# A change to a kernel

A Trainium2 kernel in raw Bass. Each change is traced through the code before it is run; then its result is given, and at the end why.

## The inputs

From the reference program:

~~~python
kernel_name = 'mk_xattn_seq_d4_seqx_r8_344c4d'
~~~

The reference program's inputs, by name, type and shape:

~~~text
x: float32 [128, 64, 128]
ctx_2048: float32 [128, 64, 256]
mask_S_fk1: float32 [64]
mask_S_fk0: float32 [64]
L0_xattn_Wq: float32 [128, 1024]
L0_xattn_Wk: float32 [256, 1024]
L0_xattn_Wv: float32 [256, 1024]
L0_xattn_Wo: float32 [1024, 128]
L0_xattn_bo: float32 [128]
L0_xattn_token_indices_A: int32 [2]
L0_xattn_token_indices_B: int32 [2]
L1_xattn_wq: float32 [128, 128]
L1_xattn_wk: float32 [256, 32]
L1_xattn_wv: float32 [256, 32]
L1_xattn_wo: float32 [128, 128]
L1_xattn_norm_w: float32 [128]
L2_xattn_wq: float32 [128, 128]
L2_xattn_wk: float32 [256, 32]
L2_xattn_wv: float32 [256, 32]
L2_xattn_wo: float32 [128, 128]
L2_xattn_norm_w: float32 [128]
L3_xattn_wq: float32 [128, 128]
L3_xattn_wk: float32 [256, 32]
L3_xattn_wv: float32 [256, 32]
L3_xattn_wo: float32 [128, 128]
L3_xattn_norm_w: float32 [128]
~~~

## The kernel

This version passes the check below.

~~~python
from contextlib import ExitStack
import numpy as np
import concourse.bass as bass
from concourse import mybir
ALU = mybir.AluOpType
ACT = mybir.ActivationFunctionType
F32 = mybir.dt.float32
BF16 = mybir.dt.bfloat16
I32 = mybir.dt.int32
AX = mybir.AxisListType.X
B, S, C, CT = 128, 64, 128, 256
G = 4
T = G * S
NG = B // G
NP = G // 2
NS = 3
NC = 3
NK = 3
NV = 3
NVB = 5
NK3 = 3
EPS = 1e-5
SCALE8 = float(np.float32(1.0) / np.sqrt(8).astype(np.float32))
CUBE = 0.375
PERIOD = 49.059999999999704
PE_TIME = {
    "cT": {0: (0,)},
    "k": {0: (12.98, 18.65, 23.14, 43.68)},
    "v": {0: (32.53, 40.51, 45.03, 55.41)},
    "k3": {0: (62.78,)},
    "v3": {0: (88.3,)},
    "xT": {0: (60.47,)},
    "q0": {0: (74.93, 76.4, 79.76, 79.3)},
    "s": {0: (87.5, 84.62), 1: (123.91, 123.39), 2: (158.56, 158.34), 3: (197.05, 196.54)},
    "t": {0: (103.15, 101.88, 103.76, 102.13),
          1: (141.75, 146.62, 140.92, 147.12),
          2: (179.62, 181.95, 180.42, 181.76),
          3: (221.32, 215.61, 218.39, 211.66)},
    "pv0": {0: (106.06, 106.79)},
    "wo0": {0: (111.43,)},
    "xt": {1: (114.43,), 2: (152.99,), 3: (190.43,)},
    "q": {1: (120.7,), 2: (154.97,), 3: (192.8,)},
    "pv": {1: (149.89,), 2: (185.99,), 3: (222.09,)},
    "wo": {1: (152.03,), 2: (187.67,), 3: (225.66,)},
}
ACT_TIME = {
    "cT": {0: (1.81,)},
    "k": {0: (10.6, 20.07, 23.55, 45.85)},
    "v": {0: (36, 42.66, 46.13, 57.45)},
    "k3": {0: (64.77,)},
    "v3": {0: (88.42,)},
    "xT": {0: (63.96,)},
    "q0": {0: (79, 79.5, 80.81, 79.73)},
    "exp": {0: (89.49, 94.53, 99.22, 94.43),
            1: (132.07, 136.78, 127.8, 131.63),
            2: (161.67, 172.56, 161.29, 169.87),
            3: (210.29, 206.64, 203.49, 205.52)},
    "et": {0: (102.77, 102.15, 103.74, 102.61),
           1: (142.78, 147.69, 142.08, 148.09),
           2: (180.61, 185.8, 180.73, 185.51),
           3: (219.52, 216.48, 216.9, 216.12)},
    "pv0": {0: (107.75, 108.68)},
    "x2": {1: (115.55,), 2: (153.48,), 3: (189.61,)},
    "xt": {1: (117.44,), 2: (153.34,), 3: (190.81,)},
    "q": {1: (120.19,), 2: (156.01,), 3: (196.02,)},
    "pv": {1: (149.34,), 2: (185.91,), 3: (223.43,)},
}
DVE_TIME = {
    "max": {0: (88.68, 89.46, 85.23, 85.02),
            1: (126.87, 129.87, 122.56, 125.91),
            2: (161.48, 164.32, 159.39, 164.82),
            3: (199.66, 199.76, 196.55, 199.14)},
    "sub": {0: (89.29, 92.14, 89.2, 92.13),
            1: (128.61, 131.02, 124.6, 126.27),
            2: (162.23, 167.99, 161.55, 166.66),
            3: (202.27, 203.32, 202.25, 203.01)},
    "sum": {0: (93, 96.54, 99.15, 97.07),
            1: (131.6, 138.45, 129.7, 131.58),
            2: (167.1, 175.32, 166.89, 170.42),
            3: (213.54, 209.34, 204.94, 208.39)},
    "rcp": {0: (95.72, 97.87, 101.39, 98.07),
            1: (135.01, 138.9, 130.69, 141.67),
            2: (172.92, 176.12, 167.47, 175.3),
            3: (215.66, 211.41, 207.49, 208.57)},
    "wo0": {0: (116.85,)},
    "ssq": {1: (117.85,), 2: (155.71,), 3: (192.61,)},
    "ms": {1: (121.3,), 2: (157.35,), 3: (194.1,)},
    "wo": {1: (151.63,), 2: (189.03,), 3: (227.73,)},
}
POOL_TIME = {
    "xb": {0: (65.79,)},
    "nrm": {0: (97.82, 98.76, 102.99, 99.91),
            1: (136.49, 142.23, 132.46, 143.07),
            2: (173.83, 175.61, 169.51, 174.51),
            3: (215.59, 209.69, 202.58, 209.52)},
}
SP_TIME = {
    "cT": {0: (98.8,)},
    "kr": {1: (77.48,), 2: (83.46,), 3: (96.16,)},
    "xT": {0: (132.03,)},
    "st": {0: (233.76,)},
}
ON_ACT = ("xT", "q0", "pv0", "xt", "q", "pv", "cT", "k", "v", "v3", "k3")
ON_DVE = ("wo0", "wo")
def steps(table):
    timed = [(g * PERIOD + slot, kind, g, l, u) for g in range(NG) for kind, layers in table.items()
             for l, slots in layers.items() for u, slot in enumerate(slots)]
    return [st for _, *st in sorted(timed)]
PE_ORDER, ACT_ORDER, DVE_ORDER, POOL_ORDER = (
    [tuple(st) for st in steps(table)] for table in (PE_TIME, ACT_TIME, DVE_TIME, POOL_TIME))
SP_ORDER = [tuple(st) for st in steps(SP_TIME)]
class Signal:
    def __init__(self, ctx, nc, name, events, inc=1):
        self.name, self.sem = name, ctx.enter_context(nc.semaphore(name))
        self.value = {ev: inc * (i + 1) for i, ev in enumerate(events)}
class Engine:
    def __init__(self, e):
        self.e, self.met = e, {}
    def wait_ge(self, signal, *events):
        v = max(signal.value[ev] for ev in events)
        if self.met.get(signal.name, 0) < v:
            self.met[signal.name] = v
            self.e.wait_ge(signal.sem, v)
def xattn_kernel(nc, t):
    with ExitStack() as ctx:
        def sb(name, shape, dt=F32):
            return ctx.enter_context(nc.sbuf_tensor(name, shape, dt))
        def of(order, *kinds):
            return [st for st in order if st[0] in kinds]
        def signal(name, events, inc=1):
            return Signal(ctx, nc, name, events, inc)
        banks = [ctx.enter_context(nc.psum_tensor(f"bank{i}", [128, 512], F32)) for i in range(8)]
        ident = sb("ident", [128, 128])
        wq0 = sb("wq0", [128, 1024])
        wk0 = sb("wk0", [128, 2, 1024])
        wv0 = sb("wv0", [128, 2, 1024])
        wo0 = sb("wo0", [128, 8, 128])
        bo = sb("bo", [128, C])
        nw = sb("nw", [128, 3])
        wqs = sb("wqs", [128, 3, 128])
        wks = sb("wks", [128, 2, 3, 32])
        wvs = sb("wvs", [128, 2, 3, 32])
        wos = sb("wos", [128, 3, 128])
        BV = sb("BV", [128, 128], BF16)
        BI = sb("BI", [128, 512], BF16)
        xin = [sb(f"xin{s}", [128, NP, C]) for s in range(NS)]
        xN = [sb(f"xN{s}", [128, NP, C]) for s in range(NS)]
        xT = [sb(f"xT{s}", [128, T]) for s in range(NS)]
        inv = [sb(f"inv{s}", [128, NP]) for s in range(NS)]
        nt = [sb(f"nt{s}", [128, 4, NP]) for s in range(NS)]
        QT = [sb(f"QT{s}", [128, 8, T]) for s in range(NS)]
        E = [[sb(f"E{s}_{u}", [128, 512]) for u in range(4)] for s in range(NS)]
        stat = [[sb(f"st{s}_{u}", [128, 24]) for u in range(4)] for s in range(NS)]
        cin = [sb(f"cin{i}", [128, NP, CT]) for i in range(3)]
        cT = [sb(f"cT{i}", [128, 2, T]) for i in range(NC)]
        VB = [sb(f"VB{i}", [128, G, 6 * 48]) for i in range(NVB)]
        K3 = [sb(f"K3{i}", [96, T]) for i in range(NK3)]
        KB = [[sb(f"KB{l}_{i}", [128, 4 * T]) for i in range(2)] for l in range(3)]
        KT = [sb(f"KT{i}", [128, 8, T]) for i in range(NK)]
        V = [sb(f"V{i}", [128, NP, 1024]) for i in range(NV)]
        x_r = t["x"].rearrange("(n p b) s c -> n (b s) p c", p=NP, b=2)
        c_r = t["ctx_2048"].rearrange("(n p b) s c -> n (b s) p c", p=NP, b=2)
        o_r = t["out"].rearrange("(n p b) s c -> n (b s) p c", p=NP, b=2)
        def heads(ap):
            return ap.rearrange("p (h k) -> p h k", k=64)
        def wide(ap):
            return ap.rearrange("p (h a) -> p h a", a=1).to_broadcast([128, 8, 64])
        bank_of, before = {}, {}
        for n, st in enumerate(of(PE_ORDER, "s")):
            bank_of[st] = banks[2 * (n % 2):2 * (n % 2) + 2]
            before[st] = of(PE_ORDER, "s")[n - 2:n - 1] if n >= 2 else []
        held, n = [None] * 4, 0
        for st in of(PE_ORDER, *ON_ACT, *ON_DVE, "t"):
            at = [(n + i) % 4 for i in range(2 if st[0] == "pv0" else 1)]
            n += len(at)
            before[st] = [held[i] for i in at if held[i]]
            bank_of[st] = [banks[4 + i] for i in at] if st[0] == "pv0" else banks[4 + at[0]]
            for i in at:
                held[i] = st
        l_ident = signal("l_ident", ["ident"], 16)
        l_wq, l_wk, l_wv = (signal(n, [n], 16) for n in ("l_wq", "l_wk", "l_wv"))
        l_sm = signal("l_sm", range(17), 16)
        l_b = signal("l_b", range(5), 16)
        l_bias = signal("l_bias", range(24), 16)
        l_x = [signal(f"l_x{s}", range(s, NG, NS), 16) for s in range(NS)]
        l_c = [signal(f"l_c{i}", range(i, NG, 3), 16) for i in range(3)]
        s_o = [signal(f"s_o{s}", range(s, NG, NS), 16) for s in range(NS)]
        l_kb = [[signal(f"l_kb{l}_{i}", [(g, n) for g in range(i, NG, 2) for n in range(16)], 16) for i in range(2)]
                for l in range(3)]
        g_zero = signal("g_zero", ["BV", "BI", "KB", *range(NVB)])
        g_xb = signal("g_xb", of(POOL_ORDER, "xb"))
        g_nrm = signal("g_nrm", of(POOL_ORDER, "nrm"))
        d_setup = signal("d_setup", range(40))
        d_w = signal("d_w", range(3))
        p_ev = signal("p_ev", of(PE_ORDER, *ON_ACT, *ON_DVE))
        p_s = signal("p_s", of(PE_ORDER, "s"))
        p_t = signal("p_t", of(PE_ORDER, "t"))
        a_ev = signal("a_ev", of(ACT_ORDER, *ON_ACT))
        a_x2 = signal("a_x2", of(ACT_ORDER, "x2"))
        a_exp = signal("a_exp", of(ACT_ORDER, "exp"))
        a_et = signal("a_et", of(ACT_ORDER, "et"))
        d_ev = signal("d_ev", of(DVE_ORDER, *ON_DVE))
        d_inv = signal("d_inv", [(*st[1:], i) for st in of(DVE_ORDER, "ms") for i in range(10)])
        d_ssq = signal("d_ssq", of(DVE_ORDER, "ssq"))
        d_max = signal("d_max", of(DVE_ORDER, "max"))
        d_sub = signal("d_sub", of(DVE_ORDER, "sub"))
        d_sum = signal("d_sum", of(DVE_ORDER, "sum"))
        d_rcp = signal("d_rcp", of(DVE_ORDER, "rcp"))
        scratch = QT[-1][0:1, :, :].rearrange("p j n -> p (j n)")
        at = [0]
        def tmp(words, pattern=None, dt=F32, **dims):
            ap = scratch[:, at[0]:at[0] + words]
            at[0] += words
            ap = ap if dt == F32 else ap.bitcast(dt)
            return ap.rearrange(pattern, **dims) if pattern else ap
        idx, idf, neg, iota = tmp(4, dt=I32), tmp(4), tmp(4), tmp(64)
        mk = tmp(128, "p (k n) -> p k n", k=2)
        eq = tmp(256, "p (k n) -> p k n", k=4)
        inn = tmp(192, "p (k n) -> p k n", k=3)
        vv = tmp(128, "p (k n) -> p k n", k=2)
        vb = tmp(192, "p (i k n) -> p i k n", dt=BF16, i=3, k=2)
        vrow = tmp(384, "p (i k b n) -> p i k b n", dt=BF16, i=3, k=2, b=2)
        irow = tmp(512, "p (k j n) -> p k j n", dt=BF16, k=2, j=8)
        def sync_program(e):
            w = Engine(e)
            e.dma_start(ident[:, :], t["c_ident"]).then_inc(l_ident.sem, 16)
            e.dma_start(xin[0][:, :, :], x_r[0]).then_inc(l_x[0].sem, 16)
            e.dma_start(cin[0][:, :, :], c_r[0]).then_inc(l_c[0].sem, 16)
            e.dma_start(wq0[:, :], t["L0_xattn_Wq"]).then_inc(l_wq.sem, 16)
            e.dma_start(wk0[:, :, :], t["L0_xattn_Wk"].rearrange("(k p) n -> p k n", p=128)).then_inc(l_wk.sem, 16)
            e.dma_start(wv0[:, :, :], t["L0_xattn_Wv"].rearrange("(k p) n -> p k n", p=128)).then_inc(l_wv.sem, 16)
            for l in range(3):
                n = f"L{l + 1}_xattn_"
                e.dma_start(wqs[:, l, :], t[n + "wq"]).then_inc(l_sm.sem, 16)
                e.dma_start(wks[:, :, l, :], t[n + "wk"].rearrange("(k p) n -> p k n", p=128)).then_inc(l_sm.sem, 16)
                e.dma_start(wvs[:, :, l, :], t[n + "wv"].rearrange("(k p) n -> p k n", p=128)).then_inc(l_sm.sem, 16)
                e.dma_start(wos[:, l, :], t[n + "wo"]).then_inc(l_sm.sem, 16)
                e.dma_start(nw[:, l:l + 1], t[n + "norm_w"].rearrange("(c a) -> c a", a=1)).then_inc(l_sm.sem, 16)
            row = t["L0_xattn_bo"]
            e.dma_start(bo[:, :], bass.AP(row.tensor, row.offset, [[0, 128], [1, C]])).then_inc(l_sm.sem, 16)
            e.dma_start(wo0[:, :, :], t["L0_xattn_Wo"].rearrange("(j p) n -> p j n", p=128)).then_inc(l_sm.sem, 16)
            for s in range(1, NS):
                e.dma_start(xin[s][:, :, :], x_r[s]).then_inc(l_x[s].sem, 16)
            for i in range(1, 3):
                e.dma_start(cin[i][:, :, :], c_r[i]).then_inc(l_c[i].sem, 16)
            e.dma_start(idx[:, 0:2], t["L0_xattn_token_indices_A"].rearrange("(a n) -> a n", a=1)).then_inc(l_b.sem, 16)
            e.dma_start(idx[:, 2:4], t["L0_xattn_token_indices_B"].rearrange("(a n) -> a n", a=1)).then_inc(l_b.sem, 16)
            e.dma_start(iota[:, :], t["c_iota"]).then_inc(l_b.sem, 16)
            e.dma_start(mk[:, 0, :], t["mask_S_fk1"].rearrange("(a n) -> a n", a=1)).then_inc(l_b.sem, 16)
            e.dma_start(mk[:, 1, :], t["mask_S_fk0"].rearrange("(a n) -> a n", a=1)).then_inc(l_b.sem, 16)
            w.wait_ge(d_setup, setup_steps - 1)
            w.wait_ge(g_zero, "BI")
            for half in range(2):
                for k in range(2):
                    for i in range(3):
                        r = 64 * half + 3 * k + i
                        e.dma_start(BV[r:r + 1, :], vrow[:, i, k, :, :].rearrange("a b n -> a (b n)")
                                    ).then_inc(l_bias.sem, 16)
                        e.dma_start(BI[r:r + 1, :], irow[:, k, :, :].rearrange("a b n -> a (b n)")
                                    ).then_inc(l_bias.sem, 16)
            for kind, g, l, u in SP_ORDER:
                s = g % NS
                if kind == "xT" and g + NS < NG:
                    w.wait_ge(d_ev, ("wo0", g, 0, 0))
                    e.dma_start(xin[s][:, :, :], x_r[g + NS]).then_inc(l_x[s].sem, 16)
                elif kind == "cT" and g + 3 < NG:
                    w.wait_ge(p_ev, ("cT", g, 0, 0))
                    e.dma_start(cin[g % 3][:, :, :], c_r[g + 3]).then_inc(l_c[g % 3].sem, 16)
                elif kind == "kr":
                    w.wait_ge(a_ev, ("k3", g, 0, 0))
                    w.wait_ge(g_zero, "KB")
                    if g >= 2:
                        w.wait_ge(p_s, ("s", g - 2, l, 0), ("s", g - 2, l, 1))
                    for r in range(4):
                        for i in range(4):
                            to, src = 32 * r + 8 * i, 32 * (l - 1) + 8 * i
                            e.dma_start(KB[l - 1][g % 2][to:to + 8, T * i:T * i + T], K3[g % NK3][src:src + 8, :]
                                        ).then_inc(l_kb[l - 1][g % 2].sem, 16)
                elif kind == "st":
                    w.wait_ge(d_ev, ("wo", g, 3, 0))
                    e.dma_start(o_r[g], xN[s][:, :, :]).then_inc(s_o[s].sem, 16)
            for g in range(NG - NS, NG):
                w.wait_ge(s_o[g % NS], g)
        def gpsimd_program(e):
            w = Engine(e)
            e.memset(BV[:, :], 0.0).then_inc(g_zero.sem, 1)
            e.memset(BI[:, :], 0.0).then_inc(g_zero.sem, 1)
            for l in range(3):
                for i in range(2):
                    m = e.memset(KB[l][i][:, :], 0.0)
            m.then_inc(g_zero.sem, 1)
            for i in range(NVB):
                e.memset(VB[i][:, :, :], 0.0).then_inc(g_zero.sem, 1)
            w.wait_ge(l_sm, 16)
            for kind, g, l, u in POOL_ORDER:
                s = g % NS
                if kind == "xb":
                    w.wait_ge(p_ev, ("xT", g, 0, 0))
                    e.tensor_tensor(xin[s][:, :, :], xin[s][:, :, :],
                                    bo[:, :].rearrange("p (a c) -> p a c", a=1).to_broadcast([128, NP, C]), ALU.add
                                    ).then_inc(g_xb.sem, 1)
                elif kind == "nrm":
                    E3 = heads(E[s][u][:, :])
                    w.wait_ge(d_rcp, ("rcp", g, l, u))
                    e.tensor_tensor(E3, E3, wide(stat[s][u][:, 16:24]), ALU.mult).then_inc(g_nrm.sem, 1)
        def tensor_program(e):
            w = Engine(e)
            def to_rows(bank, lo, src, st):
                m = e.transpose(bank[:, lo:lo + 128], src, ident[:, :])
                if st:
                    m.then_inc(p_ev.sem, 1)
            w.wait_ge(l_ident, "ident")
            for st in PE_ORDER:
                kind, g, l, u = st
                s, bank = g % NS, bank_of[st]
                for old in before[st]:
                    if kind == "s":
                        w.wait_ge(d_sub, ("sub", *old[1:3], 2 * old[3]), ("sub", *old[1:3], 2 * old[3] + 1))
                    elif old[0] == "t":
                        w.wait_ge(a_et, ("et", *old[1:]))
                    elif old[0] in ON_ACT:
                        w.wait_ge(a_ev, old)
                    else:
                        w.wait_ge(d_ev, old)
                cTg, KTg, Vg, VBg = cT[g % NC], KT[g % NK], V[g % NV], VB[g % NVB]
                if kind == "cT":
                    w.wait_ge(l_c[g % 3], g)
                    for k in range(2):
                        for p in range(NP):
                            to_rows(bank, T * k + 128 * p, cin[g % 3][:, p, 128 * k:128 * k + 128],
                                    k == 1 and p == NP - 1)
                elif kind == "k":
                    w.wait_ge(a_ev, ("cT", g, 0, 0))
                    w.wait_ge(l_wk, "l_wk")
                    for jj in range(2):
                        j = 2 * u + jj
                        for k in range(2):
                            m = e.matmul(bank[:, T * jj:T * jj + T], wk0[:, k, 128 * j:128 * j + 128], cTg[:, k, :],
                                         start=(k == 0), stop=(k == 1))
                    m.then_inc(p_ev.sem, 1)
                elif kind == "v":
                    w.wait_ge(a_ev, ("cT", g, 0, 0))
                    w.wait_ge(l_wv, "l_wv")
                    p, half = u // 2, u % 2
                    for k in range(2):
                        m = e.matmul(bank[:, :], cTg[:, k, 128 * p:128 * p + 128],
                                     wv0[:, k, 512 * half:512 * half + 512], start=(k == 0), stop=(k == 1))
                    m.then_inc(p_ev.sem, 1)
                elif kind == "v3":
                    w.wait_ge(a_ev, ("cT", g, 0, 0))
                    w.wait_ge(l_sm, 16)
                    for p in range(NP):
                        for k in range(2):
                            m = e.matmul(bank[:, 96 * p:96 * p + 96], cTg[:, k, 128 * p:128 * p + 128],
                                         wvs[:, k, :, :].rearrange("p l n -> p (l n)"), start=(k == 0), stop=(k == 1))
                    m.then_inc(p_ev.sem, 1)
                elif kind == "k3":
                    w.wait_ge(a_ev, ("cT", g, 0, 0))
                    w.wait_ge(l_sm, 16)
                    for k in range(2):
                        m = e.matmul(bank[0:96, 0:T], wks[:, k, :, :].rearrange("p l n -> p (l n)"), cTg[:, k, :],
                                     start=(k == 0), stop=(k == 1))
                    m.then_inc(p_ev.sem, 1)
                elif kind == "xT":
                    w.wait_ge(l_x[s], g)
                    for p in range(NP):
                        to_rows(bank, 128 * p, xin[s][:, p, :], p == NP - 1)
                elif kind == "q0":
                    w.wait_ge(a_ev, ("xT", g, 0, 0))
                    w.wait_ge(l_wq, "l_wq")
                    for jj in range(2):
                        j = 2 * u + jj
                        m = e.matmul(bank[:, T * jj:T * jj + T], wq0[:, 128 * j:128 * j + 128], xT[s][:, :],
                                     start=True, stop=True)
                    m.then_inc(p_ev.sem, 1)
                elif kind == "s" and l == 0:
                    w.wait_ge(l_bias, 23)
                    for b2 in range(2):
                        for h2 in range(2):
                            lo = 64 * h2
                            e.matmul(bank[h2][64 * b2:64 * b2 + 64, :], BV[lo:lo + 64, 64 * b2:64 * b2 + 64],
                                     BI[lo:lo + 64, :], start=True, stop=False, skip_group_check=True)
                    w.wait_ge(a_ev, *[("q0", g, 0, i) for i in range(4)])
                    w.wait_ge(a_ev, *[("k", g, 0, i) for i in range(4)])
                    for jj in range(4):
                        for b2 in range(2):
                            for par in range(2):
                                for h2 in range(2):
                                    lo, n, j, c = 64 * h2, 128 * u + 64 * b2, 2 * jj + par, 128 * jj + 64 * b2
                                    m = e.matmul(bank[h2][64 * par:64 * par + 64, c:c + 64],
                                                 QT[s][lo:lo + 64, j, n:n + 64], KTg[lo:lo + 64, j, n:n + 64],
                                                 start=False, stop=True, skip_group_check=True)
                    m.then_inc(p_s.sem, 1)
                elif kind == "s":
                    w.wait_ge(a_ev, ("q", g, l, 0))
                    w.wait_ge(l_kb[l - 1][g % 2], (g, 15))
                    for p in range(NP):
                        for b2 in range(2):
                            for i in range(2):
                                lo, b = 32 * (2 * u + i), 2 * p + b2
                                m = e.matmul(bank[i][64 * b2:64 * b2 + 64, 256 * p:256 * p + 256],
                                             QT[s][lo:lo + 32, 0, 64 * b:64 * b + 64],
                                             KB[l - 1][g % 2][lo:lo + 32, :].rearrange(
                                                 "p (g n) -> p g n", g=4)[:, :, 64 * b:64 * b + 64],
                                             start=True, stop=True)
                    m.then_inc(p_s.sem, 1)
                elif kind == "t":
                    w.wait_ge(g_nrm, ("nrm", g, l, u))
                    for k in range(4):
                        m = e.transpose(bank[:, 128 * k:128 * k + 128], E[s][u][:, 128 * k:128 * k + 128], ident[:, :])
                    m.then_inc(p_t.sem, 1)
                elif kind == "pv0":
                    w.wait_ge(a_et, ("et", g, 0, 2 * u), ("et", g, 0, 2 * u + 1))
                    w.wait_ge(a_ev, ("v", g, 0, 2 * u), ("v", g, 0, 2 * u + 1))
                    for j in range(8):
                        for h2 in range(2):
                            for b2 in range(2):
                                lo, h = 64 * b2, 2 * j + h2
                                m = e.matmul(bank[b2][64 * h2:64 * h2 + 64, 64 * j:64 * j + 64],
                                             Vg[lo:lo + 64, u, 64 * h:64 * h + 64],
                                             E[s][2 * u + h2][lo:lo + 64, 64 * j:64 * j + 64], start=True, stop=True)
                    m.then_inc(p_ev.sem, 1)
                elif kind == "wo0":
                    w.wait_ge(l_sm, 16)
                    w.wait_ge(a_ev, ("pv0", g, 0, 0), ("pv0", g, 0, 1))
                    for p in range(NP):
                        for j in range(8):
                            m = e.matmul(bank[:, 128 * p:128 * p + 128], QT[s][:, j, 128 * p:128 * p + 128],
                                         wo0[:, j, :], start=(j == 0), stop=(j == 7))
                    m.then_inc(p_ev.sem, 1)
                elif kind == "q":
                    w.wait_ge(a_ev, ("xt", g, l, 0))
                    w.wait_ge(d_w, 2)
                    m = e.matmul(bank[:, 0:T], wqs[:, l - 1, :], xT[s][:, :], start=True, stop=True)
                    m.then_inc(p_ev.sem, 1)
                elif kind == "xt":
                    w.wait_ge(d_ev, ("wo0" if l == 1 else "wo", g, l - 1, 0))
                    for p in range(NP):
                        to_rows(bank, 128 * p, xN[s][:, p, :], p == NP - 1)
                elif kind == "pv":
                    w.wait_ge(a_et, *[("et", g, l, i) for i in range(4)])
                    w.wait_ge(a_ev, ("v3", g, 0, 0))
                    for b in range(G):
                        for gp in range(2):
                            for r in range(4):
                                n, c = 256 * (b // 2) + 128 * gp + 64 * (b % 2), 96 * (l - 1) + 32 * gp
                                m = e.matmul(bank[32 * r:32 * r + 32, 64 * b:64 * b + 64], VBg[:, b, c:c + 32],
                                             E[s][r][:, n:n + 64], start=(gp == 0), stop=(gp == 1))
                    m.then_inc(p_ev.sem, 1)
                elif kind == "wo":
                    w.wait_ge(a_ev, ("pv", g, l, 0))
                    for p in range(NP):
                        m = e.matmul(bank[:, 128 * p:128 * p + 128], QT[s][:, 1, 128 * p:128 * p + 128],
                                     wos[:, l - 1, :], start=True, stop=True)
                    m.then_inc(p_ev.sem, 1)
        def scalar_program(e):
            w = Engine(e)
            for st in ACT_ORDER:
                kind, g, l, u = st
                s, bank = g % NS, bank_of.get(st)
                if kind == "cT":
                    w.wait_ge(p_ev, st)
                    if g >= NC:
                        w.wait_ge(p_ev, ("v3", g - NC, 0, 0), ("k3", g - NC, 0, 0), *[(k, g - NC, 0, i) for k in "kv" for i in range(4)])
                    e.copy(cT[g % NC][:, :, :].rearrange("p k n -> p (k n)"), bank[:, :]).then_inc(a_ev.sem, 1)
                elif kind == "k":
                    w.wait_ge(p_ev, st)
                    if g >= NK:
                        w.wait_ge(p_s, ("s", g - NK, 0, 0), ("s", g - NK, 0, 1))
                    e.copy(KT[g % NK][:, 2 * u:2 * u + 2, :].rearrange("p j n -> p (j n)"), bank[:, :]
                           ).then_inc(a_ev.sem, 1)
                elif kind == "v":
                    w.wait_ge(p_ev, st)
                    if g >= NV:
                        w.wait_ge(p_ev, ("pv0", g - NV, 0, 0), ("pv0", g - NV, 0, 1))
                    e.copy(V[g % NV][:, u // 2, 512 * (u % 2):512 * (u % 2) + 512], bank[:, :]).then_inc(a_ev.sem, 1)
                elif kind == "v3":
                    w.wait_ge(p_ev, st)
                    w.wait_ge(g_zero, NVB - 1)
                    if g >= NVB:
                        w.wait_ge(p_ev, ("pv", g - NVB, 3, 0))
                    for g2 in range(2):
                        for b2 in range(2):
                            m = e.copy(
                                VB[g % NVB][64 * g2:64 * g2 + 64, :, :].rearrange(
                                    "q (p b) (i c) -> q p b i c", b=2, c=48)[:, :, b2, :, 8 * g2:8 * g2 + 8],
                                bank[64 * b2:64 * b2 + 64, 0:96 * NP].rearrange(
                                    "q (p i g d) -> q p i g d", p=NP, i=6, g=2)[:, :, :, g2, :])
                    m.then_inc(a_ev.sem, 1)
                elif kind == "k3":
                    w.wait_ge(p_ev, st)
                    if g >= NK3:
                        for i in range(3):
                            w.wait_ge(l_kb[i][(g - NK3) % 2], (g - NK3, 15))
                    e.copy(K3[g % NK3][:, :], bank[0:96, 0:T]).then_inc(a_ev.sem, 1)
                elif kind == "xT":
                    w.wait_ge(p_ev, st)
                    if g >= NS:
                        w.wait_ge(p_ev, ("q", g - NS, 3, 0))
                    e.copy(xT[s][:, :], bank[:, 0:T]).then_inc(a_ev.sem, 1)
                elif kind == "q0":
                    w.wait_ge(p_ev, st)
                    w.wait_ge(l_bias, 23)
                    if g >= NS:
                        w.wait_ge(p_ev, ("wo", g - NS, 3, 0))
                        w.wait_ge(d_ssq, ("ssq", g - NS, 3, 0))
                    e.mul(QT[s][:, 2 * u:2 * u + 2, :].rearrange("p j n -> p (j n)"), bank[:, :], 0.125
                          ).then_inc(a_ev.sem, 1)
                elif kind == "exp":
                    w.wait_ge(d_sub, ("sub", g, l, u))
                    if l == 0:
                        e.activation(E[s][u][:, :], E[s][u][:, :], ACT.Exp, scale=1.0).then_inc(a_exp.sem, 1)
                    else:
                        w.wait_ge(d_inv, (g, l, 0, 9))
                        for p in range(NP):
                            m = e.activation(E[s][u][:, 256 * p:256 * p + 256], E[s][u][:, 256 * p:256 * p + 256],
                                             ACT.Exp, scale=inv[s][:, p:p + 1])
                        m.then_inc(a_exp.sem, 1)
                elif kind == "et":
                    w.wait_ge(p_t, ("t", g, l, u))
                    e.copy(E[s][u][:, :], bank_of["t", g, l, u][:, :]).then_inc(a_et.sem, 1)
                elif kind == "pv0":
                    w.wait_ge(p_ev, st)
                    for b2 in range(2):
                        n = 128 * u + 64 * b2
                        m = e.copy(QT[s][:, :, n:n + 64], bank[b2][:, :].rearrange("p (j n) -> p j n", j=8))
                    m.then_inc(a_ev.sem, 1)
                elif kind == "x2":
                    w.wait_ge(d_ev, ("wo0" if l == 1 else "wo", g, l - 1, 0))
                    if l == 1:
                        w.wait_ge(p_ev, ("wo0", g, 0, 0))
                    else:
                        w.wait_ge(d_ssq, ("ssq", g, l - 1, 0))
                    e.activation(QT[s][:, 2, :], xN[s][:, :, :].rearrange("p k c -> p (k c)"), ACT.Square
                                 ).then_inc(a_x2.sem, 1)
                elif kind == "xt":
                    w.wait_ge(p_ev, st)
                    w.wait_ge(p_ev, *([("q0", g, 0, i) for i in range(4)] if l == 1 else [("q", g, l - 1, 0)]))
                    e.copy(xT[s][:, :], bank[:, 0:T]).then_inc(a_ev.sem, 1)
                elif kind == "q":
                    w.wait_ge(p_ev, st)
                    e.copy(QT[s][:, 0, :], bank[:, 0:T]).then_inc(a_ev.sem, 1)
                elif kind == "pv":
                    w.wait_ge(p_ev, st)
                    e.copy(QT[s][:, 1, :], bank[:, 0:T]).then_inc(a_ev.sem, 1)
        def vector_setup(e, w):
            n = [0]
            def then(m):
                m.then_inc(d_setup.sem, 1)
                e.wait_ge(d_setup.sem, n[0] + 1)
                n[0] += 1
            w.wait_ge(l_b, 4)
            then(e.tensor_copy(idf[:, :], idx[:, :]))
            then(e.tensor_scalar(neg[:, :], idf[:, :], 0.0, 64.0, ALU.is_lt, ALU.mult))
            then(e.tensor_tensor(idf[:, :], idf[:, :], neg[:, :], ALU.add))
            for i in range(4):
                then(e.tensor_scalar(eq[:, i, :], iota[:, :], idf[:, i:i + 1], None, ALU.is_equal))
            then(e.tensor_tensor(inn[:, 0, :], eq[:, 0, :], eq[:, 1, :], ALU.max))
            then(e.tensor_tensor(inn[:, 1, :], eq[:, 2, :], eq[:, 3, :], ALU.max))
            then(e.tensor_tensor(inn[:, 2, :], inn[:, 0, :], inn[:, 1, :], ALU.mult))
            then(e.tensor_tensor(inn[:, 0, :], inn[:, 0, :], inn[:, 2, :], ALU.subtract))
            for i in range(8):
                then(e.tensor_copy(irow[:, :, i, :], inn[:, 0:2, :]))
            then(e.tensor_scalar(mk[:, :, :], mk[:, :, :], -1.0, 1.0, ALU.mult, ALU.add))
            then(e.tensor_scalar(vv[:, :, :], mk[:, :, :], -20.0, None, ALU.mult))
            for i in range(3):
                then(e.tensor_copy(vb[:, i, :, :], vv[:, :, :]))
                if i < 2:
                    then(e.tensor_tensor(vv[:, :, :], vv[:, :, :], vb[:, i, :, :], ALU.subtract))
            for b in range(2):
                then(e.tensor_copy(vrow[:, :, :, b, :], vb[:, :, :, :]))
            w.wait_ge(l_sm, 16)
            for l in range(3):
                e.tensor_scalar(wqs[:, l, :], wqs[:, l, :], nw[:, l:l + 1], CUBE * CUBE * SCALE8, ALU.mult, ALU.mult
                                ).then_inc(d_w.sem, 1)
            return n[0]
        setup_steps = 28
        def vector_program(e):
            w = Engine(e)
            assert vector_setup(e, w) == setup_steps
            w.wait_ge(l_ident, "ident")
            for st in DVE_ORDER:
                kind, g, l, u = st
                s, bank = g % NS, bank_of.get(st)
                if kind == "max":
                    w.wait_ge(p_s, ("s", g, l, u // 2))
                    if g >= NS and l == 0:
                        w.wait_ge(g_nrm, ("nrm", g - NS, 3, u))
                    e.tensor_reduce(stat[s][u][:, 0:8], heads(bank_of["s", g, l, u // 2][u % 2][:, :]), AX, ALU.max
                                    ).then_inc(d_max.sem, 1)
                elif kind == "sub":
                    w.wait_ge(d_max, ("max", g, l, u))
                    if g >= NS and l == 0:
                        w.wait_ge(p_ev, ("pv", g - NS, 3, 0))
                    e.tensor_tensor(heads(E[s][u][:, :]), heads(bank_of["s", g, l, u // 2][u % 2][:, :]), wide(stat[s][u][:, 0:8]),
                                    ALU.subtract).then_inc(d_sub.sem, 1)
                elif kind == "sum":
                    w.wait_ge(a_exp, ("exp", g, l, u))
                    e.tensor_reduce(stat[s][u][:, 8:16], heads(E[s][u][:, :]), AX, ALU.add).then_inc(d_sum.sem, 1)
                elif kind == "rcp":
                    w.wait_ge(d_sum, ("sum", g, l, u))
                    e.reciprocal(stat[s][u][:, 16:24], stat[s][u][:, 8:16]).then_inc(d_rcp.sem, 1)
                elif kind == "wo0":
                    w.wait_ge(p_ev, st)
                    w.wait_ge(g_xb, ("xb", g, 0, 0))
                    if g >= NS:
                        w.wait_ge(s_o[s], g - NS)
                    e.tensor_tensor(xN[s][:, :, :].rearrange("p k c -> p (k c)"), bank[:, 0:T],
                                    xin[s][:, :, :].rearrange("p k c -> p (k c)"), ALU.add).then_inc(d_ev.sem, 1)
                elif kind == "wo":
                    w.wait_ge(p_ev, st)
                    x_all = xN[s][:, :, :].rearrange("p k c -> p (k c)")
                    e.tensor_tensor(x_all, bank[:, 0:T], x_all, ALU.add).then_inc(d_ev.sem, 1)
                elif kind == "ssq":
                    w.wait_ge(a_x2, ("x2", g, l, 0))
                    if l == 1 and g >= NS:
                        w.wait_ge(d_inv, (g - NS, 3, 0, 9))
                    e.tensor_reduce(nt[s][:, 0, :], QT[s][:, 2, :].rearrange("p (k c) -> p k c", k=NP), AX, ALU.add
                                    ).then_inc(d_ssq.sem, 1)
                elif kind == "ms":
                    v, y, h, x = (nt[s][:, k, :] for k in range(4))
                    w.wait_ge(d_ssq, ("ssq", g, l, 0))
                    e.tensor_scalar(v, v, 1.0 / C, EPS, ALU.mult, ALU.add).then_inc(d_inv.sem, 1)
                    w.wait_ge(d_inv, (g, l, 0, 0))
                    e.tensor_scalar(y.bitcast(I32), v.bitcast(I32), -0.5, float(0x5F3759DF), ALU.mult, ALU.add
                                    ).then_inc(d_inv.sem, 1)
                    for i, scale, out in ((1, 1.0, y), (5, CUBE * CUBE, inv[s][:, :])):
                        w.wait_ge(d_inv, (g, l, 0, i))
                        e.tensor_tensor(x, y, y, ALU.mult).then_inc(d_inv.sem, 1)
                        w.wait_ge(d_inv, (g, l, 0, i + 1))
                        e.scalar_tensor_tensor(out=h, in0=x, scalar=scale, in1=v, op0=ALU.mult, op1=ALU.mult
                                               ).then_inc(d_inv.sem, 1)
                        w.wait_ge(d_inv, (g, l, 0, i + 2))
                        e.scalar_tensor_tensor(out=x, in0=h, scalar=-10.0 / 3.0, in1=h, op0=ALU.add, op1=ALU.mult
                                               ).then_inc(d_inv.sem, 1)
                        w.wait_ge(d_inv, (g, l, 0, i + 3))
                        e.scalar_tensor_tensor(out=out, in0=x, scalar=5.0, in1=y, op0=ALU.add, op1=ALU.mult
                                               ).then_inc(d_inv.sem, 1)
        block = ctx.enter_context(nc.Block())
        @block.sync
        def _(e):
            sync_program(e)
        @block.tensor
        def _(e):
            tensor_program(e)
        @block.scalar
        def _(e):
            scalar_program(e)
        @block.vector
        def _(e):
            vector_program(e)
        @block.gpsimd
        def _(e):
            gpsimd_program(e)
_INS = ["x", "ctx_2048", "mask_S_fk1", "mask_S_fk0", "L0_xattn_Wq", "L0_xattn_Wk", "L0_xattn_Wv", "L0_xattn_Wo",
        "L0_xattn_bo", "L0_xattn_token_indices_A", "L0_xattn_token_indices_B"] + [
    f"L{l}_xattn_{n}" for l in (1, 2, 3) for n in ("wq", "wk", "wv", "wo", "norm_w")]
def kernel(**inputs):
    import concourse.bacc as _bacc
    from concourse.bass_utils import run_bass_kernel_spmd as _run
    nc = _bacc.Bacc("TRN2", target_bir_lowering=False, num_devices=1)
    arrays, args = {}, {}
    def give(name, a):
        arrays[f"in_{name}"] = a
        args[name] = nc.dram_tensor(f"in_{name}", a.shape, mybir.dt.from_np(a.dtype), kind="ExternalInput").ap()
    for name in _INS:
        a = np.asarray(inputs[name])
        if name.endswith("_wq"):
            a = a.reshape(C, 4, 4, 8).transpose(0, 2, 1, 3).reshape(C, C)
        elif name.endswith("_wo"):
            a = a.reshape(4, 4, 8, C).transpose(1, 0, 2, 3).reshape(C, C)
        give(name, np.ascontiguousarray(a))
    rows = np.arange(128)
    give("c_ident", np.eye(128, dtype=np.float32))
    give("c_iota", np.arange(64, dtype=np.float32)[None, :])
    args["out"] = nc.dram_tensor("out_0", (B, S, C), F32, kind="ExternalOutput").ap()
    xattn_kernel(nc, args)
    r = _run(nc, [arrays], core_ids=[0])
    return r.results[0]["out_0"]
~~~

## The check

Each version is built for the chip and then run in the instruction-level simulator with its race detector on. The run must end, and the outputs must be finite and agree with the reference within bounds. A version can fail by a data race, a semaphore race, a deadlock, NaN or inf, wrong values, a read of memory that it has not written, or a refusal by the build. The simulator fills memory that was never written with NaN and refuses most reads of bytes that still belong to an earlier tile. The race detector takes semaphore waits and drains, with what follows from them, as order. Queue order serves between TensorE's matmuls and transposes, except in the row-tile case below; on another engine it does not order a compute instruction's write after an earlier compute instruction's read, whatever the distance. It also counts as data races, when nothing orders them, two engines on one PSUM bank and 32-partition quadrant, reads included; two matmuls from different row tiles of one tiling mode into one bank and quadrant; and two Pool instructions in which different Q7 cores both read or both write the same 16 partitions, the cores being counted from each operand's start partition. A wait on an engine's compute instruction covers its earlier compute instructions. Most reads of SBUF or PSUM bytes last written under another tensor's name are refused, padding included.

## Change 1, to the kernel above

~~~diff
--- before.py
+++ after.py
@@ -84,11 +84,11 @@
             3: (215.66, 211.41, 207.49, 208.57)},
     "wo0": {0: (116.85,)},
     "ssq": {1: (117.85,), 2: (155.71,), 3: (192.61,)},
-    "ms": {1: (121.3,), 2: (157.35,), 3: (194.1,)},
     "wo": {1: (151.63,), 2: (189.03,), 3: (227.73,)},
 }
 POOL_TIME = {
     "xb": {0: (65.79,)},
+    "ms": {1: (121.3,), 2: (157.35,), 3: (194.1,)},
     "nrm": {0: (97.82, 98.76, 102.99, 99.91),
             1: (136.49, 142.23, 132.46, 143.07),
             2: (173.83, 175.61, 169.51, 174.51),
@@ -189,6 +189,7 @@
                 for l in range(3)]
         g_zero = signal("g_zero", ["BV", "BI", "KB", *range(NVB)])
         g_xb = signal("g_xb", of(POOL_ORDER, "xb"))
+        g_inv = signal("g_inv", of(POOL_ORDER, "ms"))
         g_nrm = signal("g_nrm", of(POOL_ORDER, "nrm"))
         d_setup = signal("d_setup", range(40))
         d_w = signal("d_w", range(3))
@@ -200,7 +201,6 @@
         a_exp = signal("a_exp", of(ACT_ORDER, "exp"))
         a_et = signal("a_et", of(ACT_ORDER, "et"))
         d_ev = signal("d_ev", of(DVE_ORDER, *ON_DVE))
-        d_inv = signal("d_inv", [(*st[1:], i) for st in of(DVE_ORDER, "ms") for i in range(10)])
         d_ssq = signal("d_ssq", of(DVE_ORDER, "ssq"))
         d_max = signal("d_max", of(DVE_ORDER, "max"))
         d_sub = signal("d_sub", of(DVE_ORDER, "sub"))
@@ -303,6 +303,11 @@
                     E3 = heads(E[s][u][:, :])
                     w.wait_ge(d_rcp, ("rcp", g, l, u))
                     e.tensor_tensor(E3, E3, wide(stat[s][u][:, 16:24]), ALU.mult).then_inc(g_nrm.sem, 1)
+                elif kind == "ms":
+                    w.wait_ge(d_ssq, ("ssq", g, l, 0))
+                    if l == 1 and g >= NS:
+                        w.wait_ge(a_exp, *[("exp", g - NS, 3, i) for i in range(4)])
+                    e.tensor_scalar(inv[s][:, :], nt[s][:, 0, :], C * EPS, -0.5, ALU.add, ALU.pow).then_inc(g_inv.sem, 1)
         def tensor_program(e):
             w = Engine(e)
             def to_rows(bank, lo, src, st):
@@ -511,7 +516,7 @@
                     if l == 0:
                         e.activation(E[s][u][:, :], E[s][u][:, :], ACT.Exp, scale=1.0).then_inc(a_exp.sem, 1)
                     else:
-                        w.wait_ge(d_inv, (g, l, 0, 9))
+                        w.wait_ge(g_inv, ('ms', g, l, 0))
                         for p in range(NP):
                             m = e.activation(E[s][u][:, 256 * p:256 * p + 256], E[s][u][:, 256 * p:256 * p + 256],
                                              ACT.Exp, scale=inv[s][:, p:p + 1])
@@ -571,7 +576,7 @@
                 then(e.tensor_copy(vrow[:, :, :, b, :], vb[:, :, :, :]))
             w.wait_ge(l_sm, 16)
             for l in range(3):
-                e.tensor_scalar(wqs[:, l, :], wqs[:, l, :], nw[:, l:l + 1], CUBE * CUBE * SCALE8, ALU.mult, ALU.mult
+                e.tensor_scalar(wqs[:, l, :], wqs[:, l, :], nw[:, l:l + 1], SCALE8 * C ** .5, ALU.mult, ALU.mult
                                 ).then_inc(d_w.sem, 1)
             return n[0]
         setup_steps = 28
@@ -614,28 +619,9 @@
                 elif kind == "ssq":
                     w.wait_ge(a_x2, ("x2", g, l, 0))
                     if l == 1 and g >= NS:
-                        w.wait_ge(d_inv, (g - NS, 3, 0, 9))
+                        w.wait_ge(g_inv, ('ms', g - NS, 3, 0))
                     e.tensor_reduce(nt[s][:, 0, :], QT[s][:, 2, :].rearrange("p (k c) -> p k c", k=NP), AX, ALU.add
                                     ).then_inc(d_ssq.sem, 1)
-                elif kind == "ms":
-                    v, y, h, x = (nt[s][:, k, :] for k in range(4))
-                    w.wait_ge(d_ssq, ("ssq", g, l, 0))
-                    e.tensor_scalar(v, v, 1.0 / C, EPS, ALU.mult, ALU.add).then_inc(d_inv.sem, 1)
-                    w.wait_ge(d_inv, (g, l, 0, 0))
-                    e.tensor_scalar(y.bitcast(I32), v.bitcast(I32), -0.5, float(0x5F3759DF), ALU.mult, ALU.add
-                                    ).then_inc(d_inv.sem, 1)
-                    for i, scale, out in ((1, 1.0, y), (5, CUBE * CUBE, inv[s][:, :])):
-                        w.wait_ge(d_inv, (g, l, 0, i))
-                        e.tensor_tensor(x, y, y, ALU.mult).then_inc(d_inv.sem, 1)
-                        w.wait_ge(d_inv, (g, l, 0, i + 1))
-                        e.scalar_tensor_tensor(out=h, in0=x, scalar=scale, in1=v, op0=ALU.mult, op1=ALU.mult
-                                               ).then_inc(d_inv.sem, 1)
-                        w.wait_ge(d_inv, (g, l, 0, i + 2))
-                        e.scalar_tensor_tensor(out=x, in0=h, scalar=-10.0 / 3.0, in1=h, op0=ALU.add, op1=ALU.mult
-                                               ).then_inc(d_inv.sem, 1)
-                        w.wait_ge(d_inv, (g, l, 0, i + 3))
-                        e.scalar_tensor_tensor(out=out, in0=x, scalar=5.0, in1=y, op0=ALU.add, op1=ALU.mult
-                                               ).then_inc(d_inv.sem, 1)
         block = ctx.enter_context(nc.Block())
         @block.sync
         def _(e):
~~~

### Trace

1. Hunks, in order.
- The time tables move `"ms"` from DVE to Pool with the same slots 121.3, 157.35, 194.1.
- A new semaphore `g_inv` holds the Pool `ms` events; `d_inv` goes.
- Pool gains one `tensor_scalar` per `ms`: it reads `nt[s][:, 0, :]` ([128, 2]) and writes `inv[s]`.
- `exp` for l ≥ 1 waits on `g_inv`.
- `wqs` is scaled by `SCALE8 * C ** .5`.
- `ssq` at l == 1, g ≥ 3 waits on `g_inv` of g-3, l=3.
- The ten-instruction DVE `ms` block goes, and with it the use of `nt` rows 1 to 3.

2. Names and counts. NG = 32, so `of(POOL_ORDER, "ms")` has 96 tuples ("ms", g, l, 0), with values 1 to 96. The lookups `('ms', g, l, 0)` and `('ms', g - NS, 3, 0)` match that form. No use of `d_inv` remains. Each `ms` makes exactly one increment, all from Pool and in `POOL_ORDER`, so no second engine can meet a wait.

3. Arithmetic. The old step with h = y²v gave y(h² - 10h/3 + 5), which is 8/3 of the fifth-degree refinement of rsqrt. Two rounds give `inv` = rsqrt(ssq/C + EPS)/CUBE², and `wqs` carried CUBE²·SCALE8. The new `inv` is (ssq + C·EPS)^-0.5 = rsqrt(ssq/C + EPS)/sqrt(C), and `wqs` carries SCALE8·sqrt(C). The product is SCALE8·rsqrt(mean + EPS) in both. Scores before `exp` are about 80 times larger than before (11.31 against 0.1406) and `inv` smaller by that factor; all of it is fp32, and max and subtract commute with a positive scale. The values hold.

4. Is the new operand set legal on Pool? Input and output are SBUF, fp32, start partition 0, step 1, with immediates. GpSimd may not touch PSUM, and nothing here does. Is `ALU.pow` available there? The Trainium skill does not say which ALU ops GpSimd runs. Nothing printed refuses it, though nothing confirms it; this stays the residual risk. The base is a sum of squares plus 0.00128, positive, so the power is finite.

5. RAW on `nt` and `inv`. `ssq` writes `nt` row 0 and increments `d_ssq`; Pool has `w.wait_ge(d_ssq, ("ssq", g, l, 0))`. ACT reads `inv` after `w.wait_ge(g_inv, ('ms', g, l, 0))`. At g=0, l=1 that means `g_inv` ≥ 1, the first `ms`. Both reads are of bytes written under the same name.

6. Does `ms` (g, l) overwrite `inv` while `exp` (g, l-1) reads it?
- For l=2, Pool waits `ssq` (g,2), which waited `a_x2` (g,2). In ACT order x2 (g,2) is at 153.48 and the last exp (g,1) at 136.78, and a wait on x2 covers the earlier ACT work.
- For l=3, x2 is at 189.61 and the last exp (g,2) at 172.56.
- For l=1 and g ≥ 3 the code waits `a_exp` for all four exps of (g-3, 3). At g=3 those belong to g=0.
- For g < 3 and l=1 no earlier reader exists.
The write after read is ordered everywhere.

7. Does `ssq` overwrite `nt` before Pool has read it? `ssq` (g,2) waits x2 (g,2), which follows exp (g,1) on ACT, which waited `g_inv` for (g,1). The same holds for l=3. For l=1, g ≥ 3 the explicit wait on `('ms', g - NS, 3, 0)` serves, for instance g=31 waiting on g=28.

8. Which orders did the removed DVE self-waits carry? DVE order alone does not place a write after an earlier read, so each DVE reuse needs another path.
- `stat` columns 8:24: sum (g, l+1) follows exp, sub, max, `p_s`, q, xt, wo, pv, et, t, nrm, rcp, all by waits. At l=0 `max` waits nrm (g-3, 3, u).
- `E`: sub at l=0 waits pv (g-3, 3); at later layers the same chain serves.
- `xN`: wo waits `p_ev` of wo, behind pv on ACT, which is later than x2, and behind xt on PE.
- `QT[s][:, 2, :]`: x2 at l ≥ 2 waits `d_ssq` of l-1, x2 at l=1 waits wo0 on PE, and q0 waits `d_ssq` of (g-3, 3).
None rested on `d_inv`.

9. Neighbours on Pool. `nrm` and `xb` touch `E`, `stat`, `xin`, `bo`; `ms` touches `nt` and `inv`. Disjoint bytes. Consecutive `ms` on one slot start at partition 0, so the same Q7 core serves the same partitions, and step 6's chain orders them besides.

10. Can the new place in the Pool queue deadlock? Slots are relative to group g.
- Pool stalls for DVE where an nrm is timed before its rcp. nrm (g,3,2) at 202.58 needs rcp at 207.49, and ms (g+1,2) at 157.35 + 49.06 = 206.41 sits behind it. Does DVE up to 207.49 need that ms? Its users are exp (g+1,2) from 210.35 and sum from 215.95, both later. rcp (g,3,2) needs exp (g,3,2) at 203.49, which needs ms (g,3) at 194.1. No cycle.
- The other inversions, such as nrm (3,1) 209.69 against 211.41 and nrm (2,3) 174.51 against 175.3, have no ms in between modulo 49.06 (ms fall at 10.17, 23.18, 46.92).

11. Can an ms hold back an nrm that its own ssq needs? ssq (g,1) at 117.85 needs wo0 and nrm (g,0) up to 102.99, ahead of 121.3. ssq (g,2) at 155.71 needs nrm (g,1) up to 143.07, ahead of 157.35. ssq (g,3) at 192.61 needs nrm (g,2) up to 175.61, ahead of 194.1. DVE work queued before ssq also needs checking: sum (g-1,2,2) at 117.83 needs ms (g-1,2) at 108.29; sum (g+1,1,1) at 187.51 needs ms (g+1,1) at 170.36. Both ms come earlier on Pool. The `a_exp` wait at 121.3 asks for exp (g-3,3) at 210.29 - 147.18 = 63.11. At the tail, g=31, nothing further is queued behind. The queues drain.

12. Weighing. Values agree algebraically, every hazard has a wait chain, and no cycle appears. The riskiest new access is the Pool write of `inv[s]` at l=1 for g ≥ 3, closed by `w.wait_ge(a_exp, *[("exp", g - NS, 3, i) for i in range(4)])`. The remaining doubt is the acceptance of `ALU.pow` on Pool, which would be a build refusal. A pass is forecast.

Verdict before the run: it passes the check (chance of passing: 86 in 100).

### Result

The version was refused by the build.

~~~text
AssertionError: tensor_scalar on nc.gpsimd: op0=add and op1=pow must each be one of bypass, add, subtract, mult, max, min, is_equal, is_gt, is_ge, is_le, is_lt, the Pool engine's TENSOR_SCALAR op set (neuron-cc: NCC_IXCG966 "Instruction engine check failed (Pool)"; a bit-vector op pair is a Vector-engine-only form there, NCC_IBIR766). not_equal and the bit-vector ops run on nc.vector.tensor_scalar; divide, pow, mod and abs_max on neither engine's tensor_scalar
  line 663, in kernel: xattn_kernel(nc, args)
  line 638, in xattn_kernel: @block.gpsimd
  line 640, in _: gpsimd_program(e)
  line 310, in gpsimd_program: e.tensor_scalar(inv[s][:, :], nt[s][:, 0, :], C * EPS, -0.5, ALU.add, ALU.pow).then_inc(g_inv.sem, 1)
~~~

## Trying a fix

The message refuses line 310, the new Pool `e.tensor_scalar(inv[s][:, :], nt[s][:, 0, :], C * EPS, -0.5, ALU.add, ALU.pow)`: op1 is `pow`, outside Pool's TENSOR_SCALAR set, and `pow` runs on neither engine's `tensor_scalar`. Step 4 left this open as a doubt. Moving the instruction back to the DVE would not help. A repair must form (ssq + C·EPS)^-0.5 on Pool. A bit-level seed and three Newton rounds y(1.5 - 0.5·y²·v) do so, with `tensor_scalar` and `tensor_tensor` only. This keeps `ms` on Pool and the new `wqs` scale. Each of the 14 instructions reads its predecessor's result, so `g_inv` needs 14 events per `ms`; `exp` must wait for event 13, and `ssq` waits for it too.

~~~diff
--- before.py
+++ after.py
@@ -190,5 +190,5 @@
         g_zero = signal("g_zero", ["BV", "BI", "KB", *range(NVB)])
         g_xb = signal("g_xb", of(POOL_ORDER, "xb"))
-        g_inv = signal("g_inv", of(POOL_ORDER, "ms"))
+        g_inv = signal("g_inv", [(*st[1:], i) for st in of(POOL_ORDER, "ms") for i in range(14)])
         g_nrm = signal("g_nrm", of(POOL_ORDER, "nrm"))
         d_setup = signal("d_setup", range(40))
@@ -308,5 +308,18 @@
                     if l == 1 and g >= NS:
                         w.wait_ge(a_exp, *[("exp", g - NS, 3, i) for i in range(4)])
-                    e.tensor_scalar(inv[s][:, :], nt[s][:, 0, :], C * EPS, -0.5, ALU.add, ALU.pow).then_inc(g_inv.sem, 1)
+                    v, y, x = (nt[s][:, k, :] for k in range(3))
+                    e.tensor_scalar(v, v, C * EPS, 1.0, ALU.add, ALU.mult).then_inc(g_inv.sem, 1)
+                    w.wait_ge(g_inv, (g, l, 0, 0))
+                    e.tensor_scalar(y.bitcast(I32), v.bitcast(I32), -0.5, float(0x5F3759DF), ALU.mult, ALU.add
+                                    ).then_inc(g_inv.sem, 1)
+                    for i, out in ((1, y), (5, y), (9, inv[s][:, :])):
+                        w.wait_ge(g_inv, (g, l, 0, i))
+                        e.tensor_tensor(x, y, y, ALU.mult).then_inc(g_inv.sem, 1)
+                        w.wait_ge(g_inv, (g, l, 0, i + 1))
+                        e.tensor_tensor(x, x, v, ALU.mult).then_inc(g_inv.sem, 1)
+                        w.wait_ge(g_inv, (g, l, 0, i + 2))
+                        e.tensor_scalar(x, x, -0.5, 1.5, ALU.mult, ALU.add).then_inc(g_inv.sem, 1)
+                        w.wait_ge(g_inv, (g, l, 0, i + 3))
+                        e.tensor_tensor(out, y, x, ALU.mult).then_inc(g_inv.sem, 1)
         def tensor_program(e):
             w = Engine(e)
@@ -517,5 +530,5 @@
                         e.activation(E[s][u][:, :], E[s][u][:, :], ACT.Exp, scale=1.0).then_inc(a_exp.sem, 1)
                     else:
-                        w.wait_ge(g_inv, ('ms', g, l, 0))
+                        w.wait_ge(g_inv, (g, l, 0, 13))
                         for p in range(NP):
                             m = e.activation(E[s][u][:, 256 * p:256 * p + 256], E[s][u][:, 256 * p:256 * p + 256],
@@ -620,5 +633,5 @@
                     w.wait_ge(a_x2, ("x2", g, l, 0))
                     if l == 1 and g >= NS:
-                        w.wait_ge(g_inv, ('ms', g - NS, 3, 0))
+                        w.wait_ge(g_inv, (g - NS, 3, 0, 13))
                     e.tensor_reduce(nt[s][:, 0, :], QT[s][:, 2, :].rearrange("p (k c) -> p k c", k=NP), AX, ALU.add
                                     ).then_inc(d_ssq.sem, 1)
~~~

Every op is now mult or add, both in the printed Pool set. Events 0 to 13 match 2 + 3·4 increments, and each dependent step waits for its predecessor. The seed error of a few percent falls below fp32 rounding after three rounds. `ssq` still follows the last reader of `nt` row 0 through `exp` or event 13. The remaining risk is the int32 seed, proven here only on the DVE; Pool may refuse it or convert differently. A pass is likely. Chance of passing: 84 in 100.

The patched version passed the check.

The run confirms that the Pool chain builds, orders and agrees within the check's bounds; it was not run on a chip, and the int32 seed was not tested alone. "Each of the 14 instructions reads its predecessor's result" is false of the first, which reads the sum that `ssq` left in `nt` row 0. The patch cures the fault and gives up the single-instruction `ms`. "A repair must form (ssq + C·EPS)^-0.5 on Pool from add and mult" is too strong: that is one way to keep all of `ms` on Pool. The seed could also be formed on the DVE, after `ssq`.

## Why change 1 failed

The message's op set decides the case: an ALU op is legal only for a given pair of instruction form and engine, and both ops of one `tensor_scalar` must pass. The assertion is raised while the kernel is being built, so the semaphore values and the arithmetic never come into play. Before the change, the removed DVE block kept clear of the rule by computing the reciprocal square root from multiplies and adds alone.

On a chip. The build refuses this version, so no program exists and nothing reaches a chip.

The trace in hindsight. Step 4 went wrong. It asked "Is `ALU.pow` available there?", wrote "Nothing printed refuses it, though nothing confirms it", and carried the question into step 12 as a remaining doubt while forecasting a pass. The suspicion was the right one; the absence of a printed rule was given the weight of permission.

The code gave a hint but no proof. The removed DVE block built the reciprocal square root from `float(0x5F3759DF)` and two refinement rounds, nine instructions after the mean, where one `pow` would have served. No line of the passing kernel uses `ALU.pow` on any engine. Its Pool arithmetic is only `tensor_tensor` with `ALU.add` and `ALU.mult`.

Steps 5 to 11 traced orders and queues of a program that was never built, and no run of that version tests them. The target value of the step 3 algebra, with the `wqs` scale kept, is borne out within the check's bounds by the pass of the patched version, which reaches it by a seed and three Newton rounds.

To carry over. When a change brings in an ALU op that no line of the passing kernel uses in that instruction on that engine, check the pair of instruction form and engine against the op set. The build refuses `pow` in `tensor_scalar`; a seed and refinement rounds of `mult` and `add` passed on Pool.
